# A change to a kernel

A Trainium2 kernel in raw Bass. Each change is traced through the code before it is run; then its result is given, and at the end why.

## The inputs

From the reference program:

~~~python
kernel_name = 'mk_adaln_d1_jaxref_r2_f5b9ad'
~~~

The reference program's inputs, by name, type and shape:

~~~text
L0_attn_x: float32 [2, 4096, 512]
L0_attn_win_f: float32 [2048, 512]
L0_attn_wconv_f: float32 [1024, 1, 4]
L0_attn_bconv_f: float32 [1024]
L0_attn_wx_f: float32 [64, 1024]
L0_attn_wdt_f: float32 [1024, 32]
L0_attn_bdt_f: float32 [1024]
L0_attn_Alog_f: float32 [1024, 16]
L0_attn_Dp_f: float32 [1024]
L0_attn_wout_f: float32 [512, 1024]
L0_attn_win_b: float32 [2048, 512]
L0_attn_wconv_b: float32 [1024, 1, 4]
L0_attn_bconv_b: float32 [1024]
L0_attn_wx_b: float32 [64, 1024]
L0_attn_wdt_b: float32 [1024, 32]
L0_attn_bdt_b: float32 [1024]
L0_attn_Alog_b: float32 [1024, 16]
L0_attn_Dp_b: float32 [1024]
L0_attn_wout_b: float32 [512, 1024]
L0_attn_wproj: float32 [512, 1024]
L0_attn_bproj: float32 [512]
L0_ffn_weight: float32 [512, 512]
L0_ffn_bias: float32 [512]
L0_c: float32 [2, 512]
L0_wmod: float32 [512, 3072]
~~~

## The kernel

This version passes the check below. Parts that the changes do not touch are left out, as marked.

~~~python
import concourse.bass as bass
from concourse import mybir
from contextlib import ExitStack
ACT = mybir.ActivationFunctionType
ALU = mybir.AluOpType
AX = mybir.AxisListType
EXP_LN = "natural_log_exp_and_others"
SILU = "silu_and_others"
f32 = mybir.dt.float32
u32 = mybir.dt.uint32
f8 = mybir.dt.float8e4
P = 128
D = 512
DI = 1024
N = 16
# ... lines 16 to 20 left out
T = 512
TT = T // P
KD = D // P
MT = DI // P
NQ = N // 2
POS = MT * NQ
CH_DIR = ROWS // T
CHUNKS = 2 * CH_DIR
# ... lines 29 to 36 left out
TURNED = (1, 5, 9)
ASIDE = (3, 4, 7, 11)
LATE = 3
SIDE = tuple(sorted(TURNED + ASIDE))
STRAIGHT = [n for n in range(N) if n not in SIDE]
NS, NA, NT = len(STRAIGHT), len(ASIDE), len(TURNED)
PLACES = 4
JOINS = {n: min(n // 2 + LATE, NQ - 1) for n in ASIDE}
HC, HR = 4, NA
KEPT_BEHIND = 4
AHEAD = 6
GROUP = 32
NG = P // GROUP
assert MT * NS % HC == 0 and SIDE[-1] + KEPT_BEHIND < N
GENERAL = [
    ("D1", (0,), 0), ("Z0", (1, 2), 1), ("O0", (2, 2, 3, 3, 4, 4, 5, 5), 0), ("O1", (6, 6, 7, 7, 9, 9, 10, 10), 0),
    ("D2", (7,), 1), ("Z1", (9, 10), 1), ("O2", (11, 11, 12, 12, 13, 13, 14, 14), 0), ("D3", (15,), 1),
    ("O3", (15, 15, 17, 17, 18, 18, 19, 19), 0), ("Z2", (17, 18), 1), ("U0", (20, 20), 1), ("U1", (21, 21), 0),
    ("D4", (23,), 1), ("C0", (24,), 0), ("Z3", (25, 26), 1), ("U2", (26, 26), 0), ("C1", (28,), 0),
# ... lines 56 to 58 left out
    ("X", (50, 51, 53, 54), 0), ("K", (56,), 1), ("D0", (56,), 0), ("Z7", (58, 59), 0), ("H0", (58,), 1),
# ... lines 60 to 62 left out
PER_TILE = [(f"Y{(j - 1) % MT}", (j * NQ,), OWN_BANK) for j in range(MT)]
PER_TILE += [(f"T{j * N + n}", (j * NQ + n // 2 + 1,), OWN_BANK) for j in range(MT) for n in TURNED]
# ... lines 65 to 71 left out
URGENT = [f"Z{j}" for j in range(MT)] + ["U3"]
SOON = [f"T{j * N + TURNED[-1]}" for j in range(MT)]
TAKE = {name: at[-1] + (2 if name[0] in "ZTUCDXK" and name not in SOON else 1) for name, at, bank in SCHEDULE}
assert all(TAKE[name] <= POS - 1 for name in TAKE)
BY_ACT = [name for name in sorted(AT, key=lambda name: (TAKE[name], name not in URGENT, NUM[name])) if name[0] != "Y"]
EVA = len(BY_ACT)
NUM_ACT = {name: e for e, name in enumerate(BY_ACT)}
GATED = {7: (("Z", 0),), 15: (("Z", 1),), 23: (("Z", 2),), 31: (("C", 0), ("Z", 3)), 39: (("C", 2), ("Z", 4)),
         47: (("C", 4), ("Z", 5)), 53: (("C", 6), ("Z", 6)), 63: (("Z", 7),)}
assert all(TAKE[f"{kind}{m + (kind == 'C')}"] < p + (kind == "Z") and (kind == "C" or p // NQ == m) for p in GATED for kind, m in GATED[p])
assert sorted(m for p in GATED for kind, m in GATED[p] if kind == "C") == list(range(0, MT, 2))
assert sorted(m for p in GATED for kind, m in GATED[p] if kind == "Z") == list(range(MT))
PROLOGUE = ([f"H{k}" for k in range(KD)] + [f"U{m}" for m in range(MT)] + ["X", "D0", "K"] + [f"H{k}'" for k in range(KD)] + ["G"])
PRO = len(PROLOGUE)
PRO_NUM = {name: e for e, name in enumerate(PROLOGUE)}
def made_in(i, name):
    if i == 0:
        return name[0] != "O" and name != f"Y{MT - 1}"
    if i == CHUNKS - 1:
        return name[0] not in "UCXKH" and name != "D0"
    return i < CHUNKS - 2 or name[0] != "H"
# ... lines 93 to 99 stand in the diff
def batch_of_chunk(c):
    return (0, 1, 1, 0)[c // CH_SEQ] if c < CHUNKS else 0
def scan_stage(nc, io, dram):
    with ExitStack() as ctx:
        sb = lambda name, shape, dt=f32: ctx.enter_context(nc.sbuf_tensor(name, shape, dt))
        ps = lambda name, shape: ctx.enter_context(nc.psum_tensor(name, shape, f32))
        sem = lambda name: ctx.enter_context(nc.semaphore(name))
        ident = sb("ident", [P, P])
        win_u, wtap = sb("win_u", [P, RING, KD, P]), sb("wtap", [P, RING, NG, GROUP])
        win_z, skip = sb("win_z", [P, 2, KD, P]), sb("skip", [P, 2, P])
        wx, wdt, comb = sb("wx", [P, MT, RANK + 2 * N]), sb("wdt", [RANK, DI]), sb("comb", [P, MT, D])
        bconv, bdt, A = sb("bconv", [P, MT]), sb("bdt", [P, MT]), sb("A", [P, 2, MT * N])
        mods, gains, no_bias = sb("mods", [P, NB, 2, KD]), sb("gains", [P, NB, 2, KD]), sb("no_bias", [P, 1])
        taps, gtaps, stack = sb("taps", [P, MT, TAPS]), sb("gtaps", [P, 2, MT * NG]), sb("stack", [P, GROUP])
        cT, bproj, skips = sb("cT", [P, KD, NB]), sb("bproj", [P, KD]), sb("skips", [P, 2, MT])
        sign, size = sb("sign", [P, KD, NB]), sb("size", [P, KD, NB])
        eps, row_stats, mv = sb("eps", [P, 1]), sb("row_stats", [P, TT, 6]), sb("mv", [P, TT, 2])
        rstd, nb = sb("rstd", [P, TT]), sb("nb", [P, TT])
        xin, tapped = comb[:, 0:TT, :], comb[:, TT:2 * TT, :]
        pre, hist = sb("pre", [P, 2, T]), sb("hist", [P, MT, HALO])
        outev = pre
# ... lines 121 to 124 left out
        Bb, Cb = sb("Bb", [P, N, T]), sb("Cb", [P, N, T])
        sp_a, sp_r = sb("sp_a", [P, T]), sb("sp_r", [P, T])
        delta, du = sb("delta", [P, 2, T]), sb("du", [P, 2, T])
        dBu = sb("dBu", [P, AHEAD, 2, T])
        hC, hR, turned = sb("hC", [P, HC, T]), sb("hR", [P, HR, T]), sb("turned", [P, NT, T])
        CT = sb("CT", [P, 2, TT, N])
        yt = sb("yt", [P, T])
        state = sb("state", [P, MT * N])
        wmod = dBu[:, 0:4].rearrange("p a b t -> p (a b t)").rearrange("p (k n) -> p k n", k=KD)
        wgain = hR
        wout = u[:, 1].rearrange("p m t -> p (m t)").rearrange("p (k n) -> p k n", k=KD)
        wproj = xin
        halves = lambda ap: ap.rearrange("p m n -> p (m n)").rearrange("p (k n) -> p k n", k=KD)
        wout_late, wproj_late = halves(comb[:, TT:TT + 2, :]), halves(comb[:, TT + 2:TT + 4, :])
        skip_diag = Cb[:, 0:4].rearrange("p n t -> p (n t)").rearrange("p (d m c) -> p d m c", d=2, m=MT)
        wtaps = Cb[:, 4:8].rearrange("p n t -> p (n t)").rearrange("p (d m c) -> p d m c", d=2, m=MT * NG)
        scans = ps("scans", [P, PLACES, T])
        dA = [scans[:, k, :] for k in range(PLACES)]
        yT = ps("yT", [P, T])
        bg = [ps("bg0", [P, T]), ps("bg1", [P, T]), ps("bg2", [P, T])]
        consts_made, cleared = sem("consts_made"), sem("cleared")
        x_loaded, wx_loaded, wdt_loaded = sem("x_loaded"), sem("wx_loaded"), sem("wdt_loaded")
        comb_loaded = [sem("comb_loaded0"), sem("comb_loaded1")]
        bconv_loaded, A_loaded, c_loaded, small_loaded = (sem("bconv_loaded"), sem("A_loaded"), sem("c_loaded"),
                                                          sem("small_loaded"))
        wmod_loaded, wgain_loaded = [sem(f"wmod_loaded{k}") for k in range(KD)], sem("wgain_loaded")
        wout_loaded, wout_late_loaded, wproj_late_loaded = (sem("wout_loaded"), sem("wout_late_loaded"),
                                                            sem("wproj_late_loaded"))
        silu_made, mod_mm, mods_made, gain_step = sem("silu_made"), sem("mod_mm"), sem("mods_made"), sem("gain_step")
        A_made, stack_made, wtaps_made, wtaps_stored = (sem("A_made"), sem("stack_made"), sem("wtaps_made"),
                                                        sem("wtaps_stored"))
# ... lines 156 to 161 stand in the diff
                                                  sem("tapped_loaded"))
        wz_loaded, sk_loaded = ([sem(f"wz_loaded{k}") for k in range(2)], [sem(f"sk_loaded{k}") for k in range(2)])
        B_loaded, C_loaded = ([sem(f"B_loaded{q}") for q in range(NQ)], [sem(f"C_loaded{q}") for q in range(NQ)])
        dbc_stored, out_stored = sem("dbc_stored"), [sem("out_stored0"), sem("out_stored1")]
        ln_done = sem("ln_done")
        bg_ready, bg_free = sem("bg_ready"), sem("bg_free")
        hist_made = sem("hist_made")
        u_made, z_made = sem("u_made"), sem("z_made")
        dl_exp, dl_ln, delta_made, du_made = sem("dl_exp"), sem("dl_ln"), sem("delta_made"), sem("du_made")
        dA_made, dBu_made, h_made = sem("dA_made"), sem("dBu_made"), sem("h_made")
        hR_made, hR_used, side_saved = sem("hR_made"), sem("hR_used"), sem("side_saved")
        hC_made, hC_used, state_saved = sem("hC_made"), sem("hC_used"), sem("state_saved")
        yT_taken, gated = sem("yT_taken"), sem("gated")
# ... lines 175 to 181 stand in the diff
        TAKEN_TO = [PRO + sum(len(names) for names in TAKEN[:i]) for i in range(CHUNKS + 1)]
        ALL_READY, ALL_FREED = MADE_TO[CHUNKS], TAKEN_TO[CHUNKS]
        def ready(i, name):
            return MADE_TO[i] + MADE[i].index(name) + 1 if i >= 0 and made_in(i, name) else MADE_TO[max(i, 0)]
        def freed(i, name):
            return TAKEN_TO[i] + TAKEN[i].index(name) + 1
        def user_of_bank_before(i, name):
            users = [other for other, _, bank in SCHEDULE if bank == BANK[name]]
            at = i * len(users) + users.index(name) - 1
# ... lines 191 to 202 stand in the diff
            def load_x(rows, row0, place=xin, there=x_loaded):
                for tt in range(TT):
                    sp.dma_start(place[:, tt, :], io[rows][row0 + tt * P:row0 + (tt + 1) * P, :]).then_inc(there, 16)
            def load_wu(d, m):
                sp.dma_start(win_u[:, m % RING].rearrange("p k c -> p (k c)"), io["win"][d, m]).then_inc(wu_loaded[m % RING], 16)
            def load_wt(d, m):
                sp.dma_start(wtap[:, m % RING].rearrange("p j c -> p (j c)"),
                             dram["wtap"][d, m]).then_inc(wt_loaded[m % RING], 16)
            def store_pre(par, m):
                sp.dma_start(dram["pre"][par, m][:, HALO:], pre[:, m % 2, :]).then_inc(pre_stored[m % 2], 16)
            def load_tapped(par, m):
                rows = dram["pre"][par, m].rearrange("(j c) w -> c j w", c=GROUP)
                for k in range(TAPS):
                    sp.dma_start(tapped[k * GROUP:(k + 1) * GROUP, :, :], rows[:, :, k:k + T]).then_inc(tapped_loaded, 16)
            def store_hist(par):
                sp.dma_start(dram["pre"][par].rearrange("m p w -> p m w")[:, :, 0:HALO], hist[:]).then_inc(hist_stored, 16)
            def load_comb(d, half):
                sp.dma_start(comb[:, half * TT:(half + 1) * TT, :],
                             dram["comb"][d][:, half * TT * D:(half + 1) * TT * D]).then_inc(comb_loaded[half], 16)
            def load_z(d, j):
                sp.dma_start(win_z[:, j % 2].rearrange("p k c -> p (k c)"), io["win"][d, MT + j]).then_inc(wz_loaded[j % 2], 16)
# ... lines 224 to 227 left out
            def load_late(w):
                pair, half = w % TT, w // TT
                sp.dma_start(wproj_late, io["wprojT"][D:2 * D, half * HALF_D:(half + 1) * HALF_D].rearrange(
                    "(k p) n -> p k n", p=P)).then_inc(wproj_late_loaded, 16)
                sp.dma_start(wout_late, io["wout"][1][:, pair * 2 * P:(pair + 1) * 2 * P].rearrange(
                    "(k p) n -> p k n", p=P)).then_inc(wout_late_loaded, 16)
            def load_BC(s, stored, last, turned, d):
                sp.dma_start(dram["bc"][s], dbc[RANK:RANK + 2 * N, :]).then_inc(dbc_stored, 16)
                sp.wait_ge(dbc_stored, stored)
                for q in range(NQ):
                    if last is not None:
                        sp.wait_ge(dBu_made, last * NQ + q + 1)
# ... lines 240 to 242 left out
                    if last is not None:
                        if 2 * q in ASIDE or 2 * q + 1 in ASIDE:
                            sp.wait_ge(hR_used, aside(last, 2 * q + 2) + R0)
                        else:
                            sp.wait_ge(hC_made, straight(last, 2 * q + 2))
                    src = dram["bc"][s][N + 2 * q:N + 2 * q + 2, :].rearrange("n t -> (n t)")
                    sp.dma_start(Cb[:, 2 * q:2 * q + 2, :].rearrange("p n t -> p (n t)"),
                                 src.partition_broadcast(P)).then_inc(C_loaded[q], 16)
                    if q == NQ - 3 and last is not None and turned is not None:
                        sp.wait_ge(bg_ready, turned)
                        load_comb(d, 0)
            def chunk(i, s, rows, row0, d, d1, d2):
                for p in range(POS):
                    j, g = p // NQ, i * MT + p // NQ
# ... lines 257 to 273 left out
                    if 1 <= i <= MT and p == COMB_LATE + 3:
                        pair, half = (i - 1) % TT, (i - 1) // TT
                        sp.wait_ge(comb_taken, MT + i)
                        sp.dma_start(dram["comb"][1].rearrange("p (m n) -> p m n", n=D)[:, 2 * pair:2 * pair + 2, half * HALF_D:(half + 1) * HALF_D],
# ... lines 278 to 282 left out
                    if p % NQ == 1 and j > 0:
# ... lines 284 to 370 left out
            for q in range(NQ):
                sp.wait_ge(B_loaded[q], 16 * CHUNKS)
                sp.wait_ge(C_loaded[q], 16 * CHUNKS)
            for k in range(RING):
                sp.wait_ge(wu_loaded[k], 16 * len(range(k, MT, RING)) * CHUNKS)
                sp.wait_ge(wt_loaded[k], 16 * len(range(k, MT, RING)) * (CHUNKS - 1))
            for k in range(2):
                sp.wait_ge(wz_loaded[k], 64 * CHUNKS)
                sp.wait_ge(sk_loaded[k], 64 * CHUNKS)
                sp.wait_ge(comb_loaded[k], 16 * (CHUNKS - 2 + k))
                sp.wait_ge(comb_stored[k], 8 * MT + (1 - k) * 16 * MT)
                sp.wait_ge(pre_stored[k], 64 * (CHUNKS - 1))
            sp.wait_ge(hist_stored, 16 * (CHUNKS - 1))
            sp.wait_ge(tapped_loaded, 16 * TAPS * MT * (CHUNKS - 1))
            sp.wait_ge(wdt_loaded, 32 * CHUNKS)
            sp.wait_ge(taps_loaded, 16)
            sp.wait_ge(bconv_loaded, 16 * (CHUNKS - 1))
            sp.wait_ge(wx_loaded, 16 * (CHUNKS - 1))
        @block.gpsimd
        def _(pool):
            pool.memset(ident[:], 0.0).then_inc(consts_made, 1)
            pool.wait_ge(consts_made, 1)
            pool.affine_select(out=ident[:], in_=ident[:], compare_op=ALU.not_equal, fill=1.0, base=0,
# ... lines 394 to 400 stand in the diff
            for k in range(TAPS):
                pool.wait_ge(stack_made, k + 1)
                pool.affine_select(out=stack[:], in_=stack[:], compare_op=ALU.not_equal, fill=1.0, base=-k * GROUP,
                                   pattern=[[-1, GROUP]], channel_multiplier=1).then_inc(stack_made, 1)
            pool.wait_ge(stack_made, TAPS + 1)
            pool.wait_ge(small_loaded, 48)
            for d in range(2):
                pool.tensor_tensor(wtaps[:, d], stack[:].unsqueeze(1).broadcast_to([P, MT * NG, GROUP]),
                                   gtaps[:, d].unsqueeze(2).broadcast_to([P, MT * NG, GROUP]),
                                   ALU.mult).then_inc(wtaps_made, 1)
            pool.memset(dbc[:], 0.0).then_inc(consts_made, 1)
            def steps(g, m, s, made):
                pool.wait_ge(dl_ln, g + 1)
                pool.tensor_tensor(delta[:, m % 2, :], sp_a[:], sp_r[:], ALU.add).then_inc(delta_made, 1)
                pool.wait_ge(delta_made, g + 1)
                if m == 0:
                    pool.wait_ge(u_made, made)
                pool.tensor_tensor(du[:, m % 2, :], delta[:, m % 2, :], u[:, s, m, :], ALU.mult).then_inc(du_made, 1)
            steps(0, 0, 0, MT)
            for i in range(CHUNKS):
                s = i % 2
                for j in range(MT):
                    g = i * MT + j
                    pool.wait_ge(du_made, g + 1)
                    for q in range(NQ):
                        p = j * NQ + q
                        pool.wait_ge(h_made, g * N + 2 * (q + 1 - AHEAD) + H0)
                        before, pair = divmod(g * NQ + q - AHEAD, NQ)
                        for n in (2 * pair, 2 * pair + 1):
                            if before >= 0 and n in SIDE:
                                pool.wait_ge(side_saved, side(before, n) + 1)
                            if before >= 0 and n in ASIDE:
                                pool.wait_ge(hR_made, aside(before, n) + 1)
                            if before >= 0 and n in TURNED:
                                pool.wait_ge(bg_ready, ready(before // MT, f"T{before % MT * N + n}"))
                        if j == 0:
                            pool.wait_ge(B_loaded[q], i * 16 + 16)
                        pool.tensor_tensor(dBu[:, ring(g, q)], Bb[:, 2 * q:2 * q + 2, :],
                                           du[:, j % 2, :].unsqueeze(1).broadcast_to([P, 2, T]),
                                           ALU.mult).then_inc(dBu_made, 1)
                        for n in ASIDE:
                            if q == JOINS[n]:
                                k = ASIDE.index(n)
                                pool.wait_ge(h_made, g * N + n + 1 + H0)
                                pool.wait_ge(hR_used, aside(g, n) + 1)
# ... lines 446 to 449 left out
                                pool.tensor_tensor(hR[:, k, :], dBu[:, ring(g, n // 2), n % 2, :], Cb[:, n, :], ALU.mult).then_inc(hR_made, 1)
                        if q == 6 and g + 1 < CHUNKS * MT:
                            m, ms = (j + 1, s) if j + 1 < MT else (0, 1 - s)
                            pool.wait_ge(dA_made, g * N + DU0)
                            pool.wait_ge(dBu_made, g * NQ + 1)
                            steps(g + 1, m, ms, i * MT + 2 * MT)
        @block.scalar
        def _(act):
# ... lines 458 to 473 left out
            def take_u(made, bank, c, m, stored):
# ... lines 475 to 482 left out
                act.mul(hist[:, m, :], bank[:, T - HALO:T], 1.0 if (c + 1) % CH_SEQ else 0.0).then_inc(hist_made, 1)
                act.copy(pre[:, m % 2, :], bank[:]).then_inc(bg_free, 1)
# ... lines 485 to 487 left out
            def silu_u(taken, m, count, s):
                act.wait_ge(bg_free, taken)
                both = u[:, s, m:m + count, :].rearrange("p m t -> p (m t)")
                act.activation(both, both, ACT.Silu).then_inc(u_made, count)
            def take_z(made, bank, g):
                act.wait_ge(bg_ready, made)
                act.wait_ge(gated, g + 1)
                act.copy(z[:], bank[:]).then_inc(bg_free, 1)
# ... lines 496 to 498 left out
            def take_dbc(made, bank):
                act.wait_ge(bg_ready, made)
                act.copy(dbc[0:RANK + 2 * N, :], bank[0:RANK + 2 * N, :]).then_inc(bg_free, 1)
            def take_CT(made, bank, slot):
                act.wait_ge(bg_ready, made)
                rows = bank[:].rearrange("p (t n) -> p t n", t=TT)
                act.copy(CT[:, slot], rows[:, :, RANK + N:RANK + 2 * N]).then_inc(bg_free, 1)
            def take_turned(made, bank, n, s):
                act.wait_ge(bg_ready, made)
                for tt in range(TT):
                    ins = act.mul(turned[:, TURNED.index(n), tt * P:(tt + 1) * P], bank[:, tt * P:(tt + 1) * P],
# ... lines 510 to 516 left out
                    act.wait_ge(pre_stored[tt], min(c, CHUNKS - 1) * 64)
                if tt == 0 and 2 <= c <= MT + 1:
                    act.wait_ge(comb_stored[0], 8 * MT + (c - 1) * 16)
                b = batch_of_chunk(c - 1)
                act.activation(outev[:, tt % 2, :], bank[:], ACT.Identity, scale=gains[:, b, 0, tt:tt + 1],
                               bias=gains[:, b, 1, tt:tt + 1] if c <= CH_DIR else no_bias[:, 0:1]).then_inc(bg_free, 1)
            def take_comb(w, bank):
                act.wait_ge(comb_mm, w + 1)
                if w >= MT:
                    act.wait_ge(pre_stored[0], (w - MT + 2) * 64)
                elif w >= 2:
                    act.wait_ge(comb_stored[w % 2], w // 2 * 16)
                act.copy(outev[:, w % 2 if w < MT else 0, :], bank[:]).then_inc(comb_taken, 1)
            def take_yT(g, last_read):
                act.wait_ge(hC_used, straight(g + 1, 0))
                act.wait_ge(bg_ready, last_read)
                act.copy(yt[:], yT[:]).then_inc(yT_taken, 1)
            def deviation(c):
                act.wait_ge(rows_made, c + 1)
                if c > 0:
                    act.wait_ge(ln_done, c * TT)
# ... lines 538 to 543 stand in the diff
                act.activation(place[:, tt, :], place[:, tt, :], ACT.Identity, scale=rstd[:, tt:tt + 1],
                               bias=nb[:, tt:tt + 1]).then_inc(ln_done, 1)
            def step_dA(g, i, j, n):
# ... lines 547 to 562 stand in the diff
                    if k == 0:
                        act.wait_ge(wdt_loaded, i * 32 + 64)
                    take_step(made, bank, g + 1, k)
                if kind == "O":
                    if k == 0 and i == 1:
                        act.wait_ge(gain_step, 4)
                    take_out(made, bank, i, k)
                if kind == "U":
                    take_u(made, bank, i + 1, k, i * 16 + 16)
                if kind == "C":
                    if k == 0:
                        act.wait_ge(bconv_loaded, i * 16 + 16)
                    take_conv(made, bank, k, 1 - s)
                if kind == "X":
                    act.wait_ge(dbc_stored, i * 16 + 16)
                    take_dbc(made, bank)
                if kind == "T":
                    take_turned(made, bank, k % N, s)
                if kind == "K":
                    take_CT(made, bank, 1 - s)
                if kind == "H":
# ... lines 584 to 593 left out
            act.mul(A[:], A[:], -1.0).then_inc(A_made, 1)
            act.wait_ge(consts_made, 3)
            act.wait_ge(small_loaded, 48)
            for d in range(2):
                for m in range(MT):
                    ins = act.mul(skip_diag[:, d, m, :], ident[:], skips[:, d, m:m + 1])
# ... lines 600 to 623 left out
                if m == MT - 2:
                    act.dma_start(wgain[:], io["wmod"][:, 2 * D:3 * D].rearrange("(k p) n -> p k n", p=P)).then_inc(wgain_loaded, 16)
                if m == MT - 1:
                    act.dma_start(wproj, io["wprojT"][0:D].rearrange("(k p) n -> p k n", p=P)).then_inc(wout_loaded, 16)
                    act.dma_start(wout, io["wout"][0].rearrange("(k p) n -> p k n", p=P)).then_inc(wout_loaded, 16)
            nc.scalar.preload_act_table_set(EXP_LN)
            act.wait_ge(consts_made, 4)
            act.wait_ge(cleared, 1)
            take_dbc(PRO_NUM["X"] + 1, bg[PRO_NUM["X"] % 3])
            act.wait_ge(wdt_loaded, 32)
            take_step(PRO_NUM["D0"] + 1, bg[PRO_NUM["D0"] % 3], 0, 0)
            take_CT(PRO_NUM["K"] + 1, bg[PRO_NUM["K"] % 3], 0)
            step_exp(PRO_NUM["D0"] + 1)
            step_ln(0)
            act.wait_ge(A_made, 2)
            for i in range(CHUNKS):
                s = i % 2
                act.wait_ge(bg_free, freed(i - 1, "K") if i > 0 else PRO_NUM["K"] + 1)
                for j in range(MT):
                    g = i * MT + j
                    m, ms = (j + 1, s) if j + 1 < MT else (0, 1 - s)
# ... lines 645 to 652 stand in the diff
                            step_exp(freed(i, f"D{m}"))
# ... lines 654 to 660 stand in the diff
                            if p == TAKE[name] and made_in(i, name):
                                take(name, i, s, g)
                        if p in GATED:
                            nc.scalar.preload_act_table_set(SILU)
                            for kind, k in GATED[p]:
                                if kind == "C" and i + 1 < CHUNKS:
                                    silu_u(freed(i, f"C{k + 1}"), k, 2, 1 - s)
                                if kind == "Z":
                                    silu_z(freed(i, f"Z{k}"))
                            nc.scalar.preload_act_table_set(EXP_LN)
                        for name in BY_ACT:
                            if p == TAKE[name] and name not in URGENT and made_in(i, name):
                                take(name, i, s, g)
                        for w in range(MT):
                            if i == 0 and p == COMB_AT[w] + 1:
                                take_comb(w, bg[BANK["O0"]])
                        if 1 <= i <= MT and p == COMB_LATE + 3:
# ... lines 678 to 683 stand in the diff
            take_yT(MT * CHUNKS - 1, ready(CHUNKS - 1, "Y6"))
            for tt in range(TT):
                take_out(ALL_READY + tt + 2, bg[tt % 2], CHUNKS, tt)
        @block.tensor
        def _(pe):
            def bank_free(i, name):
                c, before = user_of_bank_before(i, name)
                if i == 0 and name == "U1":
                    pe.wait_ge(comb_taken, MT)
                elif 1 <= i <= MT and name == "K":
                    pe.wait_ge(comb_taken, MT + i)
                elif before is not None and before[0] == "Y":
                    pe.wait_ge(gated, c * MT + (int(before[1:]) + 2 if before != "Y7" else 1))
                elif before is not None:
                    pe.wait_ge(bg_free, freed(c, before))
            def bank_free_before(e):
                if e >= 3:
                    pe.wait_ge(bg_free, e - 2)
            def transpose_x(bank, k, c, place=xin):
                pe.wait_ge(ln_done, c * TT + TT)
                for tt in range(TT):
                    ins = nc.tensor.matmul(bank[:, tt * P:(tt + 1) * P], place[:, tt, k * P:(k + 1) * P], ident[:],
# ... lines 706 to 732 left out
            def project_dbc(bank, c, s, ms):
# ... lines 734 to 736 left out
                for m in ms:
                    if c == 0:
                        pe.wait_ge(u_made, m + 1)
                    ins = nc.tensor.matmul(bank[0:RANK + 2 * N, :], wx[:, m, :], u[:, s, m, :],
# ... lines 741 to 748 left out
            def transpose_state(bank, g, n):
                pe.wait_ge(h_made, g * N + n + 1 + H0)
                for tt in range(TT):
                    ins = nc.tensor.matmul(bank[:, tt * P:(tt + 1) * P], dBu[:, ring(g, n // 2), n % 2, tt * P:(tt + 1) * P],
# ... lines 753 to 768 left out
            def add_state(product, first):
                for tt in range(TT):
                    ins = nc.tensor.matmul(yT[:, tt * P:(tt + 1) * P], product[:, tt * P:(tt + 1) * P], ident[:],
                                           start=first and tt == 0, stop=False, is_transpose=True, skip_group_check=True)
# ... lines 773 to 800 left out
            def background(i, s, p):
                for name, at, own in SCHEDULE:
                    bank, kind, k = bg[own], name[0], int(name[1:] or 0)
                    for piece in range(len(at)):
                        if at[piece] != p or not made_in(i, name):
                            continue
                        part = lambda count: range(count // len(at) * piece, count // len(at) * (piece + 1))
                        if piece == 0:
                            bank_free(i, name)
                        if kind == "Y":
                            j, sk = k, (i * 64 if k < MT - 1 else i * 64 - 64) + (k // 2) * 16 + 16
                            turn_back(bank, i * MT + p // NQ - 1, k, s if k < MT - 1 else 1 - s, sk,
                                      freed(i if k < MT - 1 else i - 1, f"T{k * N + TURNED[-1]}"))
                        if kind == "T":
                            transpose_state(bank, i * MT + k // N, k % N)
# ... lines 816 to 836 left out
            for k in range(KD):
                pe.wait_ge(wmod_loaded[k], 16)
                for m in range(2 * KD):
                    ins = nc.tensor.matmul(scans[:, 0, m * NB:(m + 1) * NB], wmod[:, k, m * P:(m + 1) * P], cT[:, k, :],
# ... lines 841 to 872 left out
            for i in range(CHUNKS):
                s = i % 2
                for j in range(MT):
                    g = i * MT + j
                    for q in range(NQ):
                        background(i, s, j * NQ + q)
                        for m in range(MT):
                            if i == 0 and j * NQ + q == COMB_AT[m]:
# ... lines 881 to 885 left out
                        if 1 <= i <= MT and j * NQ + q == COMB_LATE:
# ... lines 887 to 890 left out
                        for n in ASIDE:
                            if q == JOINS[n]:
                                pe.wait_ge(hR_made, aside(g, n + 1))
                                add_state(hR[:, ASIDE.index(n), :], False).then_inc(hR_used, 1)
                        for n in (2 * q, 2 * q + 1):
                            if n in STRAIGHT:
                                pe.wait_ge(hC_made, straight(g, n + 1))
                                add_state(hC[:, (j * NS + STRAIGHT.index(n)) % HC, :], n == 0).then_inc(hC_used, 1)
# ... lines 899 to 905 left out
        def _(dve):
            def gate(made, bank, g, m, s):
                dve.wait_ge(bg_ready, made)
                dve.wait_ge(z_made, g + 1 + Z0)
                nc.vector.tensor_tensor(u[:, s, m, :], bank[:], z[:], ALU.mult).then_inc(gated, 1)
            def read_rows(c, tt, place=xin):
# ... lines 912 to 917 left out
                nc.vector.bn_stats(row_stats[:, tt, :], place[:, tt, :]).then_inc(rows_read, 1)
            def add_rows(c):
                dve.wait_ge(rows_read, c * TT + TT)
                if c > 0:
                    dve.wait_ge(nb_made, c)
                for tt in range(TT):
                    ins = nc.vector.bn_aggr(mv[:, tt, :], row_stats[:, tt, :])
                ins.then_inc(rows_made, 1)
            def minus_mean(c):
                dve.wait_ge(rows_made, c + 1)
                dve.wait_ge(rstd_made, c + 1)
                if c > 0:
                    dve.wait_ge(ln_done, c * TT)
                nc.vector.scalar_tensor_tensor(nb[:], mv[:, :, 0], -1.0, rstd[:], ALU.mult, ALU.mult).then_inc(nb_made, 1)
# ... lines 932 to 935 left out
            minus_mean(0)
            dve.wait_ge(mod_mm, 1)
            raw = scans[:, 0, 0:2 * KD * NB].rearrange("p (m b) -> p m b", b=NB)
# ... lines 939 to 945 left out
            minus_mean(1)
# ... lines 947 to 963 left out
            def take_gains(bank):
                dve.wait_ge(bg_ready, PRO)
                raw = bank[:, 0:KD * NB].rearrange("p (m b) -> p m b", b=NB)
                nc.vector.tensor_scalar(sign[:], raw, 0.0, 2.0, ALU.is_ge, ALU.mult).then_inc(gain_step, 1)
                nc.vector.tensor_scalar(size[:].bitcast(u32), raw.bitcast(u32), 0x7FFFFFFF, None,
                                        ALU.bitwise_and).then_inc(bg_free, 1)
            def make_gains():
                by_column = lambda ap: ap.rearrange("p k b -> p b k")
                dve.wait_ge(bg_free, PRO)
                nc.vector.tensor_scalar(size[:], size[:], 0.25, None, ALU.max).then_inc(gain_step, 1)
                dve.wait_ge(gain_step, 2)
                nc.vector.scalar_tensor_tensor(gains[:, :, 0, :], by_column(sign[:]), -1.0, by_column(size[:]), ALU.add,
                                               ALU.mult).then_inc(gain_step, 1)
                dve.wait_ge(gain_step, 3)
                dve.wait_ge(small_loaded, 48)
                nc.vector.tensor_tensor(gains[:, :, 1, :], gains[:, :, 0, :], bproj[:].unsqueeze(1).broadcast_to([P, NB, KD]),
                                        ALU.mult).then_inc(gain_step, 1)
            for i in range(CHUNKS):
                s = i % 2
                for j in range(MT):
# ... lines 984 to 989 stand in the diff
                            take_gains(bg[PRO_NUM["G"] % 3])
                        if g == 0 and q == 5:
                            make_gains()
                        for tt in range(TT):
                            if p == STATS_AT[tt] and i + 2 < CHUNKS:
# ... lines 995 to 1003 stand in the diff
                            c = j * N + n
                            dve.wait_ge(dA_made, g * N + n + 1 + DU0)
                            to = dBu[:, ring(g, q), k, :] if n in SIDE else place(n)[:]
                            nc.vector.tensor_tensor_scan(to, place(n)[:], dBu[:, ring(g, q), k, :],
                                                         state[:, c:c + 1] if i % CH_SEQ else 0.0, ALU.mult, ALU.add).then_inc(h_made, 1)
                        if q == 1 and g > 0:
                            name = f"Y{(j - 1) % MT}"
                            gate(ready(i, name), bg[OWN_BANK], g - 1, (j - 1) % MT, s if j else 1 - s)
                        pair = (2 * q, 2 * q + 1)
                        own = [n for n in pair if n in STRAIGHT]
                        for n in own:
# ... lines 1015 to 1032 stand in the diff
    HALF = PAIRS // NB
    SLOTS = 4
    with ExitStack() as ctx:
        sb = lambda name, shape, dt=f32: ctx.enter_context(nc.sbuf_tensor(name, shape, dt))
        ps = lambda name, shape: ctx.enter_context(nc.psum_tensor(name, shape, f32))
        sem = lambda name: ctx.enter_context(nc.semaphore(name))
        ident = sb("f_ident", [P, P])
        cT, cB = sb("f_cT", [P, KD, NB]), sb("f_cB", [P, NB, KD, P])
        wmod, row = sb("f_wmod", [P, KD, 3 * D]), sb("f_row", [P, D])
        SC, SH, GB, GBB = range(4)
        tab, tmp = sb("f_tab", [P, NB, 4, D]), sb("f_tmp", [P, 2, D])
        wq, wT = sb("f_wq", [P, KD, D]), sb("f_wT", [P, NB, KD, D])
        xr, pf, pb = (sb("f_x", [P, SLOTS, 2, D]), sb("f_pf", [P, SLOTS, KD, 2 * P]), sb("f_pb", [P, SLOTS, KD, 2 * P]))
        turned = sb("f_turned", [P, 2, KD, 2 * P])
        x1, nrm = sb("f_x1", [P, SLOTS, 2, D]), sb("f_nrm", [P, 2, 2, D])
        stats, mv = sb("f_st", [P, 2, 6]), sb("f_mv", [P, 2, 2])
        rstd, minus_rstd, nb = sb("f_rstd", [P, 2]), sb("f_minus_rstd", [P, 2]), sb("f_nb", [P, 2])
        scale = sb("f_scale", [P, 2, 4 * NBLK])
        ratio, grid = sb("f_ratio", [P, 4 * D]), sb("f_grid", [P, 4 * D], f8)
        xd, xdT = sb("f_xd", [P, 2, 2, D]), sb("f_xdT", [P, 2, KD, P])
        res = sb("f_res", [P, 2, 2, D])
        eps, below, pad = sb("f_eps", [P, 1]), sb("f_below", [P, 1]), sb("f_pad", [P, 1])
        spare, act_spare = sb("f_spare", [P, 1]), sb("f_act_spare", [P, 1])
        pt, po, both = ps("f_pt", [P, 2, D]), ps("f_po", [P, 2, D]), ps("f_both", [P, 2, D])
        per = ps("f_per", [P, 3, 4 * NBLK])
        amax, own, rscale = per[:, 0, :], per[:, 1, :], per[:, 2, :]
# ... lines 1059 to 1065 left out
        bn_made, stats_made, log_made, rstd_made = sem("f_bn"), sem("f_stats"), sem("f_log"), sem("f_rstd_made")
        negated, nb_made, nrm_made, scaled, h_made = (sem("f_negated"), sem("f_nb_made"), sem("f_nrm_made"),
# ... lines 1068 to 1094 left out
        def _(sp):
# ... lines 1096 to 1099 left out
            def share(direction, g):
                first = (1 + direction * CH_DIR + g // 2) * KD
                cols = slice(g % 2 * 2 * P, (g % 2 + 1) * 2 * P)
                return dram["part"][first:first + KD, :, cols].rearrange("k p t -> p k t")
# ... lines 1104 to 1125 left out
        def _(pool):
# ... lines 1127 to 1134 left out
            def modulate(r, a, b):
# ... lines 1136 to 1138 left out
                pool.tensor_tensor(nrm[:, a % 2], nrm[:, a % 2], by_row(b, SH), ALU.add).then_inc(h_made, 1)
# ... lines 1140 to 1159 left out
        def _(act):
# ... lines 1161 to 1163 left out
            for b in range(NB):
                ins = act.copy(cB[:, b], cT[:, :, b].unsqueeze(2).broadcast_to([P, KD, P]))
# ... lines 1166 to 1169 left out
            act.copy(act_spare[:], eps[:])
            act.activation(grid[:], ratio[:], ACT.Identity, bias=below[:, 0:1], saturate=False).then_inc(w_grid, 1)
            def normalize(r, a):
                act.wait_ge(stats_made, r + 1)
                wait_past(act, nrm_made, r)
                act.activation(rstd[:], mv[:, :, 1], ACT.Ln, bias=eps[:, 0:1]).then_inc(log_made, 1)
                act.wait_ge(log_made, r + 1)
                act.activation(rstd[:], rstd[:], ACT.Exp, scale=-0.5).then_inc(rstd_made, 1)
                act.wait_ge(rstd_made, r + 1)
                act.mul(minus_rstd[:], rstd[:], -1.0).then_inc(negated, 1)
                act.wait_ge(negated, r + 1)
                for t in range(2):
                    ins = act.mul(nb[:, t:t + 1], mv[:, t, 0:1], minus_rstd[:, t:t + 1])
                ins.then_inc(nb_made, 1)
                act.wait_ge(nb_made, r + 1)
                wait_past(act, ratio_made, r - 1)
                for t in range(2):
                    ins = act.activation(nrm[:, a % 2, t, :], x1[:, a % SLOTS, t, :], ACT.Identity, scale=rstd[:, t:t + 1],
                                         bias=nb[:, t:t + 1])
                ins.then_inc(nrm_made, 1)
            def turn(r, a):
# ... lines 1191 to 1193 left out
                act.copy(turned[:, a % 2], pb[:, s, :, ::-1]).then_inc(turned_made, 1)
            def step(r, a, batch):
# ... lines 1196 to 1201 left out
                act.copy(act_spare[:], eps[:])
# ... lines 1203 to 1205 left out
                for t in range(2):
                    act.wait_ge(xdT_mm, 2 * r + (t + 1))
                    wait_past(act, ffn_mm, 2 * r - 1 + t)
                    act.copy(xdT[:, t].rearrange("p k c -> p (k c)"), pt[:, t, :]).then_inc(xdT_made, 1)
# ... lines 1210 to 1274 left out
        def _(dve):
# ... lines 1276 to 1286 left out
            then_wait(nc.vector.tensor_scalar(own[:, 0:nw], amax[:, 0:nw], GRID / FP6_MAX, GRID * 1e-30, ALU.mult, ALU.max))
            then_wait(nc.vector.reciprocal(rscale[:, 0:nw], own[:, 0:nw]))
# ... lines 1289 to 1291 left out
            def residual(r, a):
# ... lines 1293 to 1303 left out
                wait_past(dve, nb_made, r)
                nc.vector.memset(pad[:], 0.0)
                for t in range(2):
                    ins = nc.vector.bn_aggr(mv[:, t, :], stats[:, t, :])
# ... lines 1308 to 1343 left out
            def divide(r, a):
                src, n = nrm[:, a % 2].rearrange("p t n -> p (t n)"), 2 * NBLK
                dve.wait_ge(h_made, r + 1)
# ... lines 1347 to 1350 left out
                nc.vector.tensor_scalar(own[:, 0:n], amax[:, 0:n], GRID / FP6_MAX, GRID * 1e-30, ALU.mult,
                                        ALU.max).then_inc(own_made, 1)
                dve.wait_ge(own_made, r + 1)
                nc.vector.reciprocal(rscale[:, 0:n], own[:, 0:n]).then_inc(rscale_made, 1)
# ... lines 1355 to 1369 left out
def program(nc, io, out):
    dram = {
# ... lines 1372 to 1375 left out
        "bc": nc.dram_tensor("bc_scratch", (2, 2 * N, T), f32).ap(),
# ... lines 1377 to 1380 left out
def kernel(**inputs):
# ... lines 1382 to 1385 left out
    both = lambda name: [a[f"L0_attn_{name}_f"], a[f"L0_attn_{name}_b"]]
    columns = lambda w: w.reshape(MT, P, -1).transpose(1, 0, 2)
    layouts = {
# ... lines 1389 to 1401 left out
        "Alog": np.stack([columns(w).reshape(P, MT * N) for w in both("Alog")], 1),
# ... lines 1403 to 1418 left out
~~~

## The check

Each version is built for the chip and then run in the instruction-level simulator with its race detector on. The run must end, and the outputs must be finite and agree with the reference within bounds. A version can fail by a data race, a semaphore race, a deadlock, NaN or inf, wrong values, a read of memory that it has not written, or a refusal by the build. The simulator fills memory that was never written with NaN and refuses most reads of bytes that still belong to an earlier tile.

## Change 1, to the kernel above

~~~diff
--- before.py
+++ after.py
@@ -93,7 +93,7 @@
 RING = 2
 NORM_POS = 54
 SCALE, SHIFT = 0, 1
-STATS_AT, RSTD_AT, NB_AT = (24, 32, 32, 40), 44, 48
+STATS_AT, RSTD_AT = (24, 32, 32, 40), 44
 COMB_AT, COMB_LATE = [3 + 2 * m for m in range(MT)], 52
 HALF_D = D // 2
 assert COMB_AT[-1] + 1 < AT["U1"][0] and AT["Z6"][-1] < COMB_LATE < AT["K"][0]
@@ -156,6 +156,7 @@
         skip_made, skip_stored = sem("skip_made"), sem("skip_stored")
         rows_read, rows_made, log_made, rstd_made, nb_made = (sem("rows_read"), sem("rows_made"), sem("log_made"),
                                                               sem("rstd_made"), sem("nb_made"))
+        mean_scaled = sem("mean_scaled")
         comb_mm, comb_taken, comb_stored = sem("comb_mm"), sem("comb_taken"), [sem("comb_stored0"), sem("comb_stored1")]
         wu_loaded, wt_loaded = ([sem(f"wu_loaded{k}") for k in range(RING)], [sem(f"wt_loaded{k}") for k in range(RING)])
         pre_stored, hist_stored, tapped_loaded = ([sem("pre_stored0"), sem("pre_stored1")], sem("hist_stored"),
@@ -175,7 +176,7 @@
         taps_loaded, conv_added = sem("taps_loaded"), sem("conv_added")
         second_loaded = sem("second_loaded")
         block = ctx.enter_context(nc.Block())
-        H0, C0, U0, R0, S0, Z0, Y0, DU0 = 2 * AHEAD, HC, HC, HR, 2, 1, 1, 1
+        H0, C0, U0, R0, Z0, Y0, DU0 = 2 * AHEAD, HC, HC, HR, 1, 1, 1
         MADE = [[name for name in BY_END if made_in(i, name)] for i in range(CHUNKS)]
         TAKEN = [[name for name in BY_ACT if made_in(i, name)] for i in range(CHUNKS)]
         MADE_TO = [PRO + sum(len(names) for names in MADE[:i]) for i in range(CHUNKS + 1)]
@@ -191,12 +192,12 @@
             while at >= 0 and not made_in(at // len(users), users[at % len(users)]):
                 at -= 1
             return (at // len(users), users[at % len(users)]) if at >= 0 else (-1, None)
+        KEEPING = [q for q in range(NQ) if 2 * q in STRAIGHT or 2 * q + 1 in STRAIGHT]
+        KEPT = len(KEEPING)
         straight = lambda g, n: g * NS + (len([k for k in STRAIGHT if k < n]) + C0)
         aside = lambda g, n: g * NA + len([k for k in ASIDE if k < n])
         side = lambda g, n: g * len(SIDE) + len([k for k in SIDE if k < n])
         ring = lambda g, q: (g * NQ + q) % AHEAD
-        KEEPING = [q for q in range(NQ) if 2 * q in STRAIGHT or 2 * q + 1 in STRAIGHT]
-        kept = lambda g, q: g * len(KEEPING) + len([k for k in KEEPING if k < q])
         place = lambda n: dA[n % PLACES]
         @block.sync
         def _(sp):
@@ -394,7 +395,7 @@
                                pattern=[[-1, P]], channel_multiplier=1).then_inc(consts_made, 1)
             pool.memset(eps[:], EPS)
             pool.memset(no_bias[:], 0.0).then_inc(consts_made, 1)
-            for started, count in ((h_made, H0), (hC_made, C0), (hC_used, U0), (hR_used, R0), (state_saved, S0),
+            for started, count in ((h_made, H0), (hC_made, C0), (hC_used, U0), (hR_used, R0),
                                    (z_made, Z0), (hist_made, 1), (dA_made, DU0), (gated, Y0), (yT_taken, Y0)):
                 pool.sem_inc(started, count)
             pool.memset(stack[:], 0.0).then_inc(stack_made, 1)
@@ -538,6 +539,13 @@
                 act.activation(rstd[:], mv[:, :, 1], ACT.Ln, bias=eps[:, 0:1]).then_inc(log_made, 1)
                 act.wait_ge(log_made, c + 1)
                 act.activation(rstd[:], rstd[:], ACT.Exp, scale=-0.5).then_inc(rstd_made, 1)
+            def minus_mean(c):
+                act.wait_ge(rstd_made, c + 1)
+                for tt in range(TT):
+                    ins = act.mul(nb[:, tt:tt + 1], mv[:, tt, 0:1], rstd[:, tt:tt + 1])
+                ins.then_inc(mean_scaled, 1)
+                act.wait_ge(mean_scaled, c - 1)
+                act.mul(nb[:], nb[:], -1.0).then_inc(nb_made, 1)
             def normalize(c, tt, place=xin):
                 if tt == 0:
                     act.wait_ge(nb_made, c + 1)
@@ -547,16 +555,24 @@
                 before, tile = (n - PLACES, g) if n >= PLACES else (n - PLACES + N, g - 1)
                 if before in STRAIGHT:
                     act.wait_ge(hC_made, straight(tile, before + 1))
-                    if before % 2 == 0 and before + 1 in STRAIGHT:
-                        act.wait_ge(state_saved, kept(tile, before // 2 + 1) + S0)
+                    if tile >= 0:
+                        act.wait_ge(state_saved, tile * KEPT + len([k for k in KEEPING if k <= before // 2]))
                 else:
                     act.wait_ge(h_made, tile * N + before + 1 + H0)
                 act.activation(place(n)[:], delta[:, j % 2, :], ACT.Exp,
                                scale=A[:, i // CH_DIR, j * N + n:j * N + n + 1]).then_inc(dA_made, 1)
-            def keep_state(g, j, n):
-                if n in SIDE:
-                    act.wait_ge(h_made, g * N + n + 1 + H0)
-                    act.copy(state[:, j * N + n:j * N + n + 1], dBu[:, ring(g, n // 2), n % 2, T - 1:T]).then_inc(side_saved, 1)
+            def keep_states(g, q):
+                pair, c = (2 * q, 2 * q + 1), g % MT * N + 2 * q
+                act.wait_ge(h_made, g * N + 2 * q + 2 + H0)
+                if pair[0] in STRAIGHT and pair[1] in STRAIGHT:
+                    first = pair[0] % PLACES
+                    act.copy(state[:, c:c + 2], scans[:, first:first + 2, T - 1]).then_inc(state_saved, 1)
+                for n in pair:
+                    if n in STRAIGHT and not (pair[0] in STRAIGHT and pair[1] in STRAIGHT):
+                        act.copy(state[:, c + n % 2:c + n % 2 + 1], place(n)[:, T - 1:T]).then_inc(state_saved, 1)
+                for n in pair:
+                    if n in SIDE:
+                        act.copy(state[:, c + n % 2:c + n % 2 + 1], dBu[:, ring(g, q), n % 2, T - 1:T]).then_inc(side_saved, 1)
             def take(name, i, s, g):
                 kind, k, made, bank = name[0], int(name[1:] or 0), ready(i, name), bg[BANK[name]]
                 if kind == "D":
@@ -645,8 +661,10 @@
                     act.wait_ge(delta_made, g + 1)
                     for q in range(NQ):
                         p = j * NQ + q
+                        behind = g * NQ + q - KEPT_BEHIND // 2
+                        if behind >= 0:
+                            keep_states(behind // NQ, behind % NQ)
                         step_dA(g, i, j, 2 * q)
-                        keep_state(g, j, 2 * q - KEPT_BEHIND)
                         if q == 1 and g > 0:
                             take_yT(g - 1, ready(i - 1, "Y6") if j == 0 else ready(i, f"Y{(j - 2) % MT}"))
                         if p == TAKE[f"D{m}"] + 1 and made_in(i, f"D{m}"):
@@ -654,7 +672,6 @@
                         if p == TAKE[f"D{m}"] + 2 and made_in(i, f"D{m}"):
                             step_ln(g + 1)
                         step_dA(g, i, j, 2 * q + 1)
-                        keep_state(g, j, 2 * q + 1 - KEPT_BEHIND)
                         if g == 0 and q == 1:
                             act.wait_ge(bg_free, PRO)
                         for name in URGENT:
@@ -678,6 +695,8 @@
                             take_comb(MT + i - 1, bg[BANK["Z6"]])
                         if p == RSTD_AT and i + 2 < CHUNKS:
                             deviation(i + 2)
+                        if p == RSTD_AT + 1 and i + 2 < CHUNKS:
+                            minus_mean(i + 2)
                         for tt in range(TT):
                             if p == NORM_POS + tt and i + 2 < CHUNKS:
                                 normalize(i + 2, tt)
@@ -984,6 +1003,7 @@
                     g = i * MT + j
                     if i % CH_SEQ:
                         dve.wait_ge(side_saved, side(g - MT + 1, 0))
+                        dve.wait_ge(state_saved, (g - MT + 1) * KEPT)
                     for q in range(NQ):
                         p = j * NQ + q
                         if g == 0 and q == 1:
@@ -995,9 +1015,6 @@
                                 read_rows(i + 2, tt)
                         if p == STATS_AT[-1] and i + 2 < CHUNKS:
                             add_rows(i + 2)
-                        if p == NB_AT and i + 2 < CHUNKS:
-                            minus_mean(i + 2)
-                        dve.wait_ge(state_saved, kept(g, q) + S0)
                         dve.wait_ge(dBu_made, g * NQ + q + 1)
                         for k in range(2):
                             n = 2 * q + k
@@ -1015,18 +1032,11 @@
                             c = j * N + n
                             dve.wait_ge(h_made, g * N + n + 1 + H0)
                             bank = place(n)
-                            if len(own) == 1:
-                                nc.vector.tensor_copy(state[:, c:c + 1], bank[:, T - 1:T]).then_inc(state_saved, 1)
                             dve.wait_ge(hC_used, straight(g, n) - C0 + 1)
                             if j == 0 and n == own[0]:
                                 dve.wait_ge(C_loaded[q], i * 16 + 16)
                             nc.vector.tensor_tensor(hC[:, (j * NS + STRAIGHT.index(n)) % HC, :], bank[:],
                                                     Cb[:, n, :], ALU.mult).then_inc(hC_made, 1)
-                            if n == pair[0]:
-                                dve.wait_ge(h_made, g * N + n + 2 + H0)
-                            if n == pair[0] and len(own) == 2:
-                                nc.vector.tensor_copy(state[:, c:c + 2],
-                                                      scans[:, n % PLACES:n % PLACES + 2, T - 1]).then_inc(state_saved, 1)
             gate(ALL_READY + 1, bg[OWN_BANK], MT * CHUNKS - 1, MT - 1, 1)
 def final_stage(nc, io, dram, out):
     PAIRS = ROWS // (2 * P)
~~~

### Trace

1. The hunks, in order.
- a. `NB_AT` is removed.
- b. New semaphore `mean_scaled`.
- c. `S0` is removed.
- d. `KEEPING` moves up, `KEPT` is added, `kept` is removed.
- e. Pool no longer pre-increments `state_saved`.
- f. New ScalarE `minus_mean`: reads `mv`, `rstd`, writes `nb`; uses `rstd_made`, `mean_scaled`, `nb_made`.
- g. `step_dA` gets a new `state_saved` wait; `keep_state` becomes `keep_states`, which copies from the PSUM `scans` banks and `dBu` into `state`.
- h, i. `keep_states` is called two pairs behind, before `step_dA(2q)`; the old calls go.
- j. ScalarE `minus_mean(i + 2)` at p = 45.
- k. New DVE wait on `state_saved` per tile.
- l. DVE loses its loop `minus_mean` and its per-q `state_saved` wait.
- m. DVE loses its state copies and one `h_made` wait.

2. Constants. SIDE = (1,3,4,5,7,9,11), STRAIGHT = [0,2,6,8,10,12,13,14,15]. KEEPING = [0,1,3,4,5,6,7], since pair 2 = (4,5) is all SIDE; KEPT = 7. `NB_AT`, `S0` and `kept` have no remaining use in the printed lines.

3. `minus_mean`, increments. The DVE version still serves c = 0 and 1 in the prologue and increments only `nb_made`. The ScalarE version runs for c = i + 2 = 2, 3, …, and each call adds 1 to `mean_scaled` on the last `act.mul` of its loop. After the call for c the count reaches c − 1: 1 for c = 2, 2 for c = 3, CHUNKS − 2 for the last, c = CHUNKS − 1. Does `act.wait_ge(mean_scaled, c - 1)` cover this call's increment? For c = 2 it waits for 1, which only this call gives; for c = 3 it waits for 2, likewise. The apparent off-by-two is correct. The increment sits on the last of four muls, the ScalarE queue being strict FIFO according to the Trainium skill, "PSUM — Partial Sum Buffer".

4. `minus_mean`, hazards. `wait_ge(rstd_made, c + 1)` covers the `rstd` write of `deviation(c)` at p = 44. `mv` is covered by `act.wait_ge(rows_made, c + 1)` in `deviation`, and the overwrite of `nb` against `normalize(c - 1)` by `act.wait_ge(ln_done, c * TT)` there. DVE's next `add_rows(c + 1)` waits `nb_made >= c + 1`; `nb_made` is 2 after the prologue and c + 1 after the negation, which follows the `mean_scaled` wait. `normalize` waits for the same value. The result is −mean·rstd as before, and `act.mul` with a [P,1] operand appears in `final_stage` and is a legal scale pointer. These waits close the `nb` path.

5. `state_saved` counts. `keep_states(g, q)` adds exactly 1 for each q in KEEPING. In `step_dA` for n = 4, g = 0: before = 0, tile = 0, wait for 1, given by `keep_states(0, 0)` issued just ahead at q = 2. For n = 6: before = 2, wait for 2, from pair 1. For n = 10: before = 6, pairs ≤ 3 number 3. For g = 1, n = 0: before = 12, tile 0, wait for 6, from `keep_states(0, 6)` at g = 1, q = 0. For n = 1: before = 13, also 6. For n = 2: 7. With tile = −1 the wait is skipped. Every count names the copy of that bank, so the overwrite of `place(n)` follows the copy.

6. Deadlock? `keep_states(g, q)` waits `h_made >= g*N + 2q + 2 + H0`, the scans of pair q. These need `dA_made` for n ≤ 2q + 1, issued two q earlier, and `dBu_made`. Pool's `side_saved` wait lags AHEAD = 6 pairs, and the copies lag 2. The last two pairs of the final tile are never copied; the printed waits reach at most `(g - MT + 1) * KEPT` and tile g − 1. Does the earlier `h_made` wait stall against the DVE `gate`? `step_dA(2q + 1)` already needed the same scan, but one step later; at q = 2 ScalarE now waits for scans 0, 1, and DVE's gate at q = 1 follows scans 2, 3. At q = 3 it waits for scans 2, 3, which precede the gate. At q = 4 it waits for scans 4, 5, behind the gate, whose `z_made` came from the previous tile. No cycle shows.

7. State reads by the scan. `dve.wait_ge(state_saved, (g - MT + 1) * KEPT)` asks for all seven copies of tile g − MT, long issued. The overwrite of `state[:, c]` follows the `h_made` wait of the scan that reads it. SIDE copies keep the ascending order that `side()` counts. Ordered on both sides.

8. PSUM banks. `scans` is [P, 4, 512] fp32, so each `place(n)` is one 2 KiB bank. ScalarE now reads `place(n)[:, T - 1:T]` after only `act.wait_ge(h_made, g * N + 2 * q + 2 + H0)`. On DVE, after the two scans of pair q comes `nc.vector.tensor_tensor(hC[...], bank[:], Cb[:, n, :], ...)`, reading the same bank on all 128 partitions after `dve.wait_ge(h_made, g * N + n + 1 + H0)`. Is either read ordered against the other?
- g = 0, q = 0: ScalarE has issued dA 0 to 3 and blocks in `keep_states(0, 0)` until `h_made` = 14. Scan 1 raises it to 14. ScalarE then copies from bank 0 while DVE starts the `hC` product on bank 0, after `hC_used` (pre-incremented) and `C_loaded[0]`.
- `keep_states` has no `hC_made` wait; `act.wait_ge(hC_made, straight(tile, before + 1))` comes in `step_dA`, after the copy.
- DVE's only `state_saved` wait is MT tiles behind.
- Pair 6: ScalarE reads banks 0 and 1 (n = 12, 13) at `h_made` for scan 13, and DVE reads bank 0 then bank 1 from the same moment.
The Trainium skill, "PSUM — Partial Sum Buffer", states that two engines on one bank and quadrant at once raise a collision error, reads against reads and disjoint columns included. Before the change both reads were on DVE. Now they are on two engines, and nothing orders them. This is a bank conflict, and it recurs for every pair in KEEPING.

9. A smaller bank question: does DVE's later scan write into a bank that ScalarE still copies? The scan of n + 4 waits `dA_made`, which follows the `state_saved` wait of step 5, so that overlap is excluded. The removed `h_made` wait served only the removed pair copy.

10. Weighing. The semaphore counts of `mean_scaled`, `nb_made` and `state_saved` all agree, and no deadlock was found. The unordered ScalarE and VectorE reads of a `scans` bank in step 8 exist on every schedule, from the first pair of the first tile. Whether the detector flags a pair of reads is not printed; if it does not, values are right and the version passes. The forecast is a data race by PSUM bank conflict.

Verdict before the run: it fails with a data race (chance of passing: 30 in 100).

### Result

The version failed with a data race.

~~~text
PsumBankConflict: PSUM bank conflict (core 0): Activation READ(scans) and the earlier DVE READ(scans) both use PSUM bank 2, partitions 0-31, and nothing orders them: the earlier instruction is DVE instruction #75 and engine Activation is only synchronized with DVE instructions through #74.
Prior Instruction I-82883 : DVE TensorTensor wait:S[C_loaded1]>=16 out=[dt.float32@hC_set+512:[[2048, 128], [1, 512]]] in=[dt.float32@scans_set+1024:[[2048, 128], [1, 512]], dt.float32@Cb_set+1024:[[8192, 128], [1, 512]]] op=AluOpType.mult  update:S[hC_made]++1
Current Instruction I-18642 : ACT TensorCopy wait:S[h_made]>=16 out=[dt.float32@state_set+2:[[128, 128], [1, 1]]] in=[dt.float32@scans_set+1535:[[2048, 128], [1, 1]]]  update:S[state_saved]++1
~~~

## Trying a fix

Step 8 found this fault. The message shows it at pair 1: DVE's product from bank 2 (`scans_set+1024`, n = 2) against ScalarE's copy into `state_set+2`, released by `h_made` >= 16 = 2 + 2 + H0. The copy needs the pair's `hC_made` count, `straight(g, 2 * q + 2)`.

~~~diff
--- before.py
+++ after.py
@@ -565,4 +565,5 @@
                 pair, c = (2 * q, 2 * q + 1), g % MT * N + 2 * q
                 act.wait_ge(h_made, g * N + 2 * q + 2 + H0)
+                act.wait_ge(hC_made, straight(g, 2 * q + 2))
                 if pair[0] in STRAIGHT and pair[1] in STRAIGHT:
                     first = pair[0] % PLACES
~~~

Every bank copy now follows both scans and all `hC` products of its pair, and `state_saved` still guards the next write. `step_dA(2q)` already waited for the even product; only products 13 and 15 are awaited earlier, at q = 0 and q = 1, and DVE reaches both without the new tile's dA. Pair 2 adds no stricter count. A deadlock looks unlikely; a fault hidden in the moved `minus_mean` or a left-out line is the remaining risk. Chance of passing: 86 in 100.

The patched version passed the check.

The run confirms that ordering the copies behind the `hC` products removes the conflict; the patched version was not run on a chip. The patch cures the fault and keeps the copies on ScalarE. It gives up the overlap of a bank copy with its pair's products, and in mixed pairs the `dBu` copy waits for the straight product too. The unconditional wait is redundant for pair 2.

## Why change 1 failed

The rule that decides the case comes from the Trainium skill, "PSUM — Partial Sum Buffer": two engines on one bank and quadrant at once collide, reads against reads included. Before the change the state copy and the `hC` product both stood on VectorE, and the rule is between two engines.

By that page a chip would be harmed (not run): when the reads overlap, `PSUM_COLLISION` is raised and colliding readers mostly get wrong data.

The trace in hindsight. The forecast before the run was right, and step 8 decided it. Steps 8 and 10 were wrong that the conflict starts "from the first pair of the first tile", on bank 0. At g = 0, q = 1 ScalarE runs `act.wait_ge(bg_free, PRO)`, and the prologue's last release of `bg_free` comes from `take_gains`, which VectorE issues after the n = 0 product. Pair 0 of tile 0 is therefore ordered before `keep_states(0, 0)`, and the message accordingly names pair 1.

Step 6 was wrong that the printed waits reach at most tile g − 1: as step 5 counted, `step_dA` for n = 4 and above waits on copies of tile g itself, up to pair 5 at n = 14, which is still copied in time. The result settles step 10's doubt: the detector flags two reads. Step 6's claim that `z_made` "came from the previous tile" rested on the left-out `silu_z`. The patched version leaves `act.wait_ge(mean_scaled, c - 1)` unchanged and passes in the simulator, which agrees with step 3.

To carry over. When an access to a PSUM bank moves to another engine, list the other engines' accesses to that bank and quadrant, reads included, and check that a chain of semaphore waits orders the moved access against each. A wait on the producer alone releases both readers together.
